# State-space phase: placement of the per-group table and input loads in the software pipeline over channel groups

A Trainium2 kernel in Tile, reviewed for correctness before it was run.

## The reference

~~~python
import numpy as np
import jax
import jax.numpy as jnp
def _softmax(x, axis=-1):
    return jax.nn.softmax(x, axis=axis)
def _gelu(x):
    return jax.nn.gelu(x, approximate=True)
def _silu(x):
    return jax.nn.silu(x)
def _sigmoid(x):
    return jax.nn.sigmoid(x)
def _layernorm(x, axis=-1, eps=1e-05):
    m = jnp.mean(x, axis=axis, keepdims=True)
    v = jnp.var(x, axis=axis, keepdims=True)
    return (x - m) / jnp.sqrt(v + eps)
def _scatter_add(tgt, idx, src, axis=0):
    return tgt.at[idx].add(src)
def _segment_sum(src, seg, n):
    return jax.ops.segment_sum(src, seg, n)
kernel_name = 'mk_xattn_ffn_d1_seqx_r2_69ca5d'
def setup_inputs(seed: int=0):
    np.random.seed(seed)
    _w = jnp.asarray
    def _rec_inputs():
        import jax
        import jax.numpy as jnp
        _rk = jax.random.key(seed)
        x = 7.22e-05 + 1 * jax.random.normal(jax.random.fold_in(_rk, 1), (1, 4096, 512), jnp.float32)
        _lenS = 4096 - jax.random.randint(jax.random.fold_in(_rk, 7), (1,), 0, max(1, 4096 // 4) + 1, jnp.int32)
        _lenS2 = 3202 - jax.random.randint(jax.random.fold_in(_rk, 8), (1,), 0, max(1, 3202 // 4) + 1, jnp.int32)
        _ctx_768P = jax.random.normal(jax.random.fold_in(_rk, 11), (1, 16, 384), jnp.float32)
        _ctx_768c = jax.random.dirichlet(jax.random.fold_in(_rk, 511), 0.3 * jnp.ones((16,), jnp.float32), (1, 3202))
        _ctx_768t = jnp.einsum('bsk,bkd->bsd', _ctx_768c, _ctx_768P)
        _ctx_768t = _ctx_768t * jax.lax.rsqrt(jnp.mean(jnp.square(_ctx_768t)) + 1e-12) * 0.953939
        ctx_768 = 3.88148e-05 + 0.999967 * (_ctx_768t + 0.3 * jax.random.normal(jax.random.fold_in(_rk, 611), (1, 3202, 384), jnp.float32))
        _validS = jnp.arange(4096)[None, :] < _lenS[:, None]
        _validS2 = jnp.arange(3202)[None, :] < _lenS2[:, None]
        _causal = jnp.tril(jnp.ones((4096, 4096), dtype=bool))
        mask_BxS_bf1 = jnp.ones((1, 4096), dtype=bool)
        mask_BxS2_bf1 = jnp.ones((1, 3202), dtype=bool)
        return (x, ctx_768, mask_BxS_bf1, mask_BxS2_bf1)
    x, ctx_768, mask_BxS_bf1, mask_BxS2_bf1 = _rec_inputs()
    def _L0_xattn_setup():
        import jax, jax.numpy as jnp
        import numpy as np
        B, T, DT, G, DV = (16, 256, 512, 288, 384)
        H, DH = (4, 32)
        INNER = H * DH
        HID = 4 * DT
        N_STATE = 64
        K_TOP = 32
        def layernorm(x, g, b, eps=1e-05):
            m = x.mean(-1, keepdims=True)
            v = x.var(-1, keepdims=True)
            return (x - m) * jax.lax.rsqrt(v + eps) * g + b
        def s4d(x, log_dt, A_re, A_im, C_re, C_im, D_skip):
            Bb, L, D = x.shape
            dt = jnp.exp(log_dt)
            A = A_re + 1j * A_im
            C = C_re + 1j * C_im
            dtA = dt[:, None] * A
            dC = C * (jnp.exp(dtA) - 1.0) / A
            powers = jnp.exp(dtA[:, :, None] * jnp.arange(L))
            K = 2.0 * jnp.einsum('dn,dnl->dl', dC, powers).real
            n = 2 * L
            Kf = jnp.fft.rfft(K, n=n, axis=-1)
            xf = jnp.fft.rfft(x, n=n, axis=1)
            y = jnp.fft.irfft(xf * Kf.T[None], n=n, axis=1)[:, :L]
            return y + x * D_skip
        key = jax.random.key(seed)
        ks = jax.random.split(key, 16)
        s = 0.02
        inp = {'x_text': jax.random.normal(ks[0], (B, T, DT), jnp.float32), 'x_vision': jax.random.normal(ks[1], (B, G, DV), jnp.float32), 'text_mask': jnp.ones((B, T), bool), 'vision_mask': jnp.ones((B, G), bool), 'Wq': jax.random.normal(ks[2], (DT, INNER), jnp.float32) * s, 'Wk': jax.random.normal(ks[3], (DV, INNER), jnp.float32) * s, 'Wv': jax.random.normal(ks[4], (DV, DT), jnp.float32) * s, 'W_film_in': jax.random.normal(ks[5], (DT, 2 * DT), jnp.float32) * s, 'b_film_in': jnp.zeros((2 * DT,), jnp.float32), 'W_film_out': jax.random.normal(ks[6], (DT, 2 * DT), jnp.float32) * s, 'b_film_out': jnp.zeros((2 * DT,), jnp.float32), 'g_norm_in': jnp.ones((DT,), jnp.float32), 'b_norm_in': jnp.zeros((DT,), jnp.float32), 'g_norm_out': jnp.ones((DT,), jnp.float32), 'b_norm_out': jnp.zeros((DT,), jnp.float32), 'g_ffn': jnp.ones((DT,), jnp.float32), 'b_ffn': jnp.zeros((DT,), jnp.float32), 'W1': jax.random.normal(ks[7], (DT, HID), jnp.float32) * s, 'b1': jnp.zeros((HID,), jnp.float32), 'W2': jax.random.normal(ks[8], (HID, DT), jnp.float32) * s, 'b2': jnp.zeros((DT,), jnp.float32), 'log_dt': jnp.log(0.001) + jax.random.uniform(ks[9], (DT,), jnp.float32) * (jnp.log(0.1) - jnp.log(0.001)), 'A_re': -0.5 * jnp.ones((DT, N_STATE), jnp.float32), 'A_im': jnp.tile(jnp.pi * jnp.arange(N_STATE, dtype=jnp.float32), (DT, 1)), 'C_re': jax.random.normal(ks[10], (DT, N_STATE), jnp.float32) * 0.5 ** 0.5, 'C_im': jax.random.normal(ks[11], (DT, N_STATE), jnp.float32) * 0.5 ** 0.5, 'D_skip': jax.random.normal(ks[12], (DT,), jnp.float32), 'mod_gate': jnp.array(0.5, jnp.float32)}
        return inp
    _L0_xattn_all = _L0_xattn_setup()
    _L0_xattn_in = {k: v for k, v in _L0_xattn_all.items() if k in ('Wq', 'Wk', 'Wv', 'W_film_in', 'b_film_in', 'W_film_out', 'b_film_out', 'g_norm_in', 'b_norm_in', 'g_norm_out', 'b_norm_out', 'g_ffn', 'b_ffn', 'W1', 'b1', 'W2', 'b2', 'log_dt', 'A_re', 'A_im', 'C_re', 'C_im', 'D_skip', 'mod_gate')}
    del _L0_xattn_all
    def _L0_ffn_setup():
        import jax, jax.numpy as jnp
        import numpy as np
        B, S, D_MODEL, D_HIDDEN = (4, 1024, 512, 2048)
        def act_quant(x):
            scale = 127.0 / jnp.clip(jnp.max(jnp.abs(x), axis=-1, keepdims=True), 1e-05)
            return jnp.clip(jnp.round(x * scale), -128, 127) / scale
        def weight_quant(w):
            scale = 1.0 / jnp.clip(jnp.mean(jnp.abs(w)), 1e-05)
            return jnp.clip(jnp.round(w * scale), -1, 1) / scale
        def bit_linear(x, w):
            xq = x + jax.lax.stop_gradient(act_quant(x) - x)
            wq = w + jax.lax.stop_gradient(weight_quant(w) - w)
            return jnp.einsum('bsd,hd->bsh', xq, wq)
        def depthwise_conv1d(x_bcl, w, b):
            y = jax.lax.conv_general_dilated(x_bcl, w, window_strides=(1,), padding=[(1, 1)], dimension_numbers=('NCH', 'OIH', 'NCH'), feature_group_count=x_bcl.shape[1])
            return y + b[None, :, None]
        key = jax.random.key(seed)
        ks = jax.random.split(key, 5)
        lim1 = 1.0 / np.sqrt(D_MODEL)
        lim2 = 1.0 / np.sqrt(D_HIDDEN)
        limc = 1.0 / np.sqrt(3.0)
        return {'x': jax.random.normal(ks[0], (B, S, D_MODEL), dtype=jnp.float32), 'w1': jax.random.uniform(ks[1], (D_HIDDEN, D_MODEL), jnp.float32, -lim1, lim1), 'conv_w': jax.random.uniform(ks[2], (D_HIDDEN, 1, 3), jnp.float32, -limc, limc), 'conv_b': jax.random.uniform(ks[3], (D_HIDDEN,), jnp.float32, -limc, limc), 'w2': jax.random.uniform(ks[4], (D_MODEL, D_HIDDEN), jnp.float32, -lim2, lim2)}
    _L0_ffn_all = _L0_ffn_setup()
    _L0_ffn_in = {k: v for k, v in _L0_ffn_all.items() if k in ('w1', 'conv_w', 'conv_b', 'w2')}
    del _L0_ffn_all
    return {'x': x, 'ctx_768': ctx_768, 'mask_BxS_bf1': mask_BxS_bf1, 'mask_BxS2_bf1': mask_BxS2_bf1, 'L0_xattn_Wq': _L0_xattn_in['Wq'], 'L0_xattn_Wk': _L0_xattn_in['Wk'], 'L0_xattn_Wv': _L0_xattn_in['Wv'], 'L0_xattn_W_film_in': _L0_xattn_in['W_film_in'], 'L0_xattn_b_film_in': _L0_xattn_in['b_film_in'], 'L0_xattn_W_film_out': _L0_xattn_in['W_film_out'], 'L0_xattn_b_film_out': _L0_xattn_in['b_film_out'], 'L0_xattn_g_norm_in': _L0_xattn_in['g_norm_in'], 'L0_xattn_b_norm_in': _L0_xattn_in['b_norm_in'], 'L0_xattn_g_norm_out': _L0_xattn_in['g_norm_out'], 'L0_xattn_b_norm_out': _L0_xattn_in['b_norm_out'], 'L0_xattn_g_ffn': _L0_xattn_in['g_ffn'], 'L0_xattn_b_ffn': _L0_xattn_in['b_ffn'], 'L0_xattn_W1': _L0_xattn_in['W1'], 'L0_xattn_b1': _L0_xattn_in['b1'], 'L0_xattn_W2': _L0_xattn_in['W2'], 'L0_xattn_b2': _L0_xattn_in['b2'], 'L0_xattn_log_dt': _L0_xattn_in['log_dt'], 'L0_xattn_A_re': _L0_xattn_in['A_re'], 'L0_xattn_A_im': _L0_xattn_in['A_im'], 'L0_xattn_C_re': _L0_xattn_in['C_re'], 'L0_xattn_C_im': _L0_xattn_in['C_im'], 'L0_xattn_D_skip': _L0_xattn_in['D_skip'], 'L0_xattn_mod_gate': _L0_xattn_in['mod_gate'], 'L0_ffn_w1': _L0_ffn_in['w1'], 'L0_ffn_conv_w': _L0_ffn_in['conv_w'], 'L0_ffn_conv_b': _L0_ffn_in['conv_b'], 'L0_ffn_w2': _L0_ffn_in['w2']}
def reference(x, ctx_768, mask_BxS_bf1, mask_BxS2_bf1, L0_xattn_Wq, L0_xattn_Wk, L0_xattn_Wv, L0_xattn_W_film_in, L0_xattn_b_film_in, L0_xattn_W_film_out, L0_xattn_b_film_out, L0_xattn_g_norm_in, L0_xattn_b_norm_in, L0_xattn_g_norm_out, L0_xattn_b_norm_out, L0_xattn_g_ffn, L0_xattn_b_ffn, L0_xattn_W1, L0_xattn_b1, L0_xattn_W2, L0_xattn_b2, L0_xattn_log_dt, L0_xattn_A_re, L0_xattn_A_im, L0_xattn_C_re, L0_xattn_C_im, L0_xattn_D_skip, L0_xattn_mod_gate, L0_ffn_w1, L0_ffn_conv_w, L0_ffn_conv_b, L0_ffn_w2):
    import jax
    import jax.numpy as jnp
    def _L0_xattn_ref(x_text, x_vision, text_mask, vision_mask, Wq, Wk, Wv, W_film_in, b_film_in, W_film_out, b_film_out, g_norm_in, b_norm_in, g_norm_out, b_norm_out, g_ffn, b_ffn, W1, b1, W2, b2, log_dt, A_re, A_im, C_re, C_im, D_skip, mod_gate):
        import jax, jax.numpy as jnp
        import numpy as np
        B, T, DT, G, DV = (16, 256, 512, 288, 384)
        H, DH = (4, 32)
        INNER = H * DH
        HID = 4 * DT
        N_STATE = 64
        K_TOP = 32
        def layernorm(x, g, b, eps=1e-05):
            m = x.mean(-1, keepdims=True)
            v = x.var(-1, keepdims=True)
            return (x - m) * jax.lax.rsqrt(v + eps) * g + b
        def s4d(x, log_dt, A_re, A_im, C_re, C_im, D_skip):
            Bb, L, D = x.shape
            dt = jnp.exp(log_dt)
            A = A_re + 1j * A_im
            C = C_re + 1j * C_im
            dtA = dt[:, None] * A
            dC = C * (jnp.exp(dtA) - 1.0) / A
            powers = jnp.exp(dtA[:, :, None] * jnp.arange(L))
            K = 2.0 * jnp.einsum('dn,dnl->dl', dC, powers).real
            n = 2 * L
            Kf = jnp.fft.rfft(K, n=n, axis=-1)
            xf = jnp.fft.rfft(x, n=n, axis=1)
            y = jnp.fft.irfft(xf * Kf.T[None], n=n, axis=1)[:, :L]
            return y + x * D_skip
        Bb, Tt, D = x_text.shape
        Gg = x_vision.shape[1]
        Q = (x_text @ Wq).reshape(Bb, Tt, H, DH)
        K = (x_vision @ Wk).reshape(Bb, Gg, H, DH)
        scores = jnp.einsum('bthd,bghd->bhtg', Q, K) / np.sqrt(DH).astype(np.float32)
        scores = jnp.where(vision_mask[:, None, None, :], scores, -jnp.inf)
        topv, topi = jax.lax.top_k(scores, K_TOP)
        probs = jax.nn.softmax(topv, axis=-1)
        bi = jnp.arange(Bb)[:, None, None, None]
        hi = jnp.arange(H)[None, :, None, None]
        ti = jnp.arange(Tt)[None, None, :, None]
        attn = jnp.zeros_like(scores).at[bi, hi, ti, topi].set(probs)
        attn_mean = attn.mean(axis=1)
        V = x_vision @ Wv
        c_t = jnp.einsum('btg,bgd->btd', attn_mean, V)
        c_t = c_t * text_mask[..., None]
        x = layernorm(x_text, g_norm_in, b_norm_in)
        scale_in, shift_in = jnp.split(c_t @ W_film_in + b_film_in, 2, axis=-1)
        x = x * (1.0 + mod_gate * scale_in) + mod_gate * shift_in
        y = s4d(x, log_dt, A_re, A_im, C_re, C_im, D_skip)
        scale_out, shift_out = jnp.split(c_t @ W_film_out + b_film_out, 2, axis=-1)
        y = y * (1.0 + mod_gate * scale_out) + mod_gate * shift_out
        xt = x_text + y
        h = layernorm(xt, g_ffn, b_ffn)
        h = jax.nn.gelu(h @ W1 + b1, approximate=False) @ W2 + b2
        xt = xt + h
        return layernorm(xt, g_norm_out, b_norm_out)
    def _L0_ffn_ref(x, w1, conv_w, conv_b, w2):
        import jax, jax.numpy as jnp
        import numpy as np
        B, S, D_MODEL, D_HIDDEN = (4, 1024, 512, 2048)
        def act_quant(x):
            scale = 127.0 / jnp.clip(jnp.max(jnp.abs(x), axis=-1, keepdims=True), 1e-05)
            return jnp.clip(jnp.round(x * scale), -128, 127) / scale
        def weight_quant(w):
            scale = 1.0 / jnp.clip(jnp.mean(jnp.abs(w)), 1e-05)
            return jnp.clip(jnp.round(w * scale), -1, 1) / scale
        def bit_linear(x, w):
            xq = x + jax.lax.stop_gradient(act_quant(x) - x)
            wq = w + jax.lax.stop_gradient(weight_quant(w) - w)
            return jnp.einsum('bsd,hd->bsh', xq, wq)
        def depthwise_conv1d(x_bcl, w, b):
            y = jax.lax.conv_general_dilated(x_bcl, w, window_strides=(1,), padding=[(1, 1)], dimension_numbers=('NCH', 'OIH', 'NCH'), feature_group_count=x_bcl.shape[1])
            return y + b[None, :, None]
        h = bit_linear(x, w1)
        h = depthwise_conv1d(h.transpose(0, 2, 1), conv_w, conv_b)
        h = h.transpose(0, 2, 1)
        h = jax.nn.silu(h)
        return bit_linear(h, w2)
    x = x + _L0_xattn_ref(_layernorm(x, axis=-1), ctx_768, mask_BxS_bf1, mask_BxS2_bf1, L0_xattn_Wq, L0_xattn_Wk, L0_xattn_Wv, L0_xattn_W_film_in, L0_xattn_b_film_in, L0_xattn_W_film_out, L0_xattn_b_film_out, L0_xattn_g_norm_in, L0_xattn_b_norm_in, L0_xattn_g_norm_out, L0_xattn_b_norm_out, L0_xattn_g_ffn, L0_xattn_b_ffn, L0_xattn_W1, L0_xattn_b1, L0_xattn_W2, L0_xattn_b2, L0_xattn_log_dt, L0_xattn_A_re, L0_xattn_A_im, L0_xattn_C_re, L0_xattn_C_im, L0_xattn_D_skip, L0_xattn_mod_gate)
    x = x + _L0_ffn_ref(_layernorm(x, axis=-1), L0_ffn_w1, L0_ffn_conv_w, L0_ffn_conv_b, L0_ffn_w2)
    return x
_drawn_inputs = setup_inputs
def setup_inputs(seed=0):
    import zlib
    import numpy as np
    out = dict(_drawn_inputs(seed))
    spreads = {'L0_xattn_b_film_in': (0.0, 0.1),
     'L0_xattn_b_film_out': (0.0, 0.277),
     'L0_xattn_g_norm_in': (1.0, 0.2),
     'L0_xattn_b_norm_in': (0.0, 0.1),
     'L0_xattn_g_norm_out': (1.0, 0.2),
     'L0_xattn_b_norm_out': (0.0, 0.1),
     'L0_xattn_g_ffn': (1.0, 0.6),
     'L0_xattn_b_ffn': (0.0, 0.8),
     'L0_xattn_b1': (0.0, 0.523),
     'L0_xattn_b2': (0.0, 0.283),
     'L0_xattn_A_re': (-0.5, 0.2)}
    factors = {}
    for name, (base, spread) in spreads.items():
        noise = np.random.default_rng([zlib.crc32(name.encode()), seed]).standard_normal(out[name].shape)
        drawn = base * np.exp(spread * noise) if base else spread * noise
        out[name] = jnp.asarray(drawn.astype(out[name].dtype))
    for name, factor in factors.items():
        out[name] = (out[name] * factor).astype(out[name].dtype)
    return out
~~~

## The kernel before

This version deadlocked:

~~~text
DeadlockException: Deadlock detected!
Tile tab_17145 (needed by I-17146, InstDMACopy from kernel.py::939) is waiting for a slot of tag 'tab' (without tag= or offset=, a tile's tag is its name) of pool 's_tab' (bufs=3); all of that tag's slots are held by tab_16193, tab_16310, tab_16634.
If the tiles on a line above must be live at the same time, raise bufs= for their tag or give some of them another tag.
  line 1714, in kernel: with tile.TileContext(nc) as tc:
~~~

Parts that the change does not touch are left out, as marked.

~~~python
import math
from contextlib import ExitStack
import numpy as np
import concourse.bass as bass
import concourse.tile as tile
from concourse import mybir
from concourse.masks import make_identity
F32 = mybir.dt.float32
BF16 = mybir.dt.bfloat16
I32 = mybir.dt.int32
U8 = mybir.dt.uint8
AF = mybir.ActivationFunctionType
ALU = mybir.AluOpType
AX = mybir.AxisListType
PSUM = bass.MemoryType.PSUM
DRAM = bass.MemoryType.DRAM
P = 128
T = 4096
NT = T // P
D = 512
ND = D // P
G = 3202
NG = 26
DV = 384
NDV = DV // P
H = 4
DH = 32
KTOP = 32
HID = 2048
NH = HID // P
NS = 64
EPS = 1e-5
QSCALE = 1.0 / math.sqrt(DH)
MAGIC = 12582912.0
NEG_MASK = -1e30
NEG_TAKEN = -3e38
TWO_PI_A = 6.28125
TWO_PI_B = 0.0019340515136718750
TWO_PI_C = 2.0 * math.pi - TWO_PI_A - TWO_PI_B
LN2_A = 0.693359375
LN2_B = math.log(2.0) - LN2_A
class Env:
    def __init__(self, tc, ctx):
        self.tc = tc
        self.nc = nc = tc.nc
        c = self.c = ctx.enter_context(tc.tile_pool(name="const", bufs=1, reuse_waits="tile"))
        self.ident = c.tile([P, P], F32, name="ident")
        make_identity(nc, self.ident)
        self.ones = c.tile([P, P], F32, name="ones")
        nc.gpsimd.memset(self.ones, 1.0)
        self.mhalf = c.tile([P, 1], F32, name="mhalf")
        nc.gpsimd.memset(self.mhalf, -0.5)
        self.mone = c.tile([P, 1], F32, name="mone")
        nc.gpsimd.memset(self.mone, -1.0)
        self.stats = c.tile([P, NT, 2], F32, name="stats")
    def norm_stats(self, pool, x, mean_rstd):
        nc = self.nc
        st = pool.tile([P, 6], F32, name="bn_st")
        nc.vector.bn_stats(out=st, in_=x)
        mv = pool.tile([P, 2], F32, name="bn_mv")
        nc.vector.bn_aggr(out=mv, in_=st)
        ve = pool.tile([P, 1], F32, name="bn_ve")
# ... lines 63 to 71 left out
def attention_general(env, io, x1r, film_out):
    tc, nc, ident = env.tc, env.nc, env.ident
    with ExitStack() as ctx:
        wp = ctx.enter_context(tc.tile_pool(name="a_const", bufs=1, reuse_waits="tile"))
        kT = wp.tile([P, G], F32, name="kT")
        ctxn = wp.tile([P, NG, DV], F32, name="ctxn")
        wvf = wp.tile([P, NDV, 4 * D], F32, name="wvf")
        wq = wp.tile([P, ND, P], F32, name="wq")
        g_in = wp.tile([P, D], F32, name="g_in")
        b_in = wp.tile([P, D], F32, name="b_in")
        rev = wp.tile([P, P], F32, name="rev")
        maskrow = wp.tile([P, G], BF16, name="maskrow")
        ones_bf = wp.tile([P, P], BF16, name="ones_bf")
        bias = wp.tile([P, D], F32, name="bias")
        pick = wp.tile([P, 4, P], F32, name="pick")
        csc = wp.tile([P, NT], F32, name="csc")
# ... lines 88 to 93 left out
        with tc.tile_pool(name="a_setup", bufs=1, reuse_waits="tile") as sp, tc.tile_pool(
            name="a_setup_ps", bufs=3, space=PSUM, reuse_waits="tile") as pp:
            ctxT = sp.tile([P, NDV, G], F32, name="ctxT")
            wk = sp.tile([P, NDV, P], F32, name="wk")
# ... lines 98 to 100 left out
            vm = sp.tile([P, G], U8, name="vm")
# ... lines 102 to 110 left out
            for n0 in range(0, G, 512):
                n = min(512, G - n0)
                ps = pp.tile([P, 512], F32, name="ps_setup")
# ... lines 114 to 119 left out
            wvT = sp.tile([P, ND, DV], F32, name="wvT")
            nc.sync.dma_start(wvT, io["WvT"].rearrange("(c p) v -> p c v", p=P))
            for f, name in enumerate(("W_film_in", "W_film_out")):
                wf = sp.tile([P, ND, 2 * D], F32, name=f"wf{f}")
                nc.sync.dma_start(wf, io[name].rearrange("(c p) m -> p c m", p=P))
                for v in range(NDV):
                    for n in range(2):
                        ps = pp.tile([P, 512], F32, name="ps_setup")
# ... lines 128 to 134 left out
            gate = sp.tile([P, 1], F32, name="gate")
# ... lines 136 to 146 left out
            tm = sp.tile([P, NT], U8, name="tm")
# ... lines 148 to 155 left out
        with (
            tc.tile_pool(name="a_s", bufs=5, reuse_waits="tile") as bp,
            tc.tile_pool(name="a_w", bufs=1, reuse_waits="tile") as bw,
            tc.tile_pool(name="a_at", bufs=1, reuse_waits="tile") as ap_,
            tc.tile_pool(name="a_sm", bufs=2, reuse_waits="tile") as sm,
            tc.tile_pool(name="a_ps_s", bufs=2, space=PSUM, reuse_waits="tile") as ps_s,
            tc.tile_pool(name="a_ps_t", bufs=2, space=PSUM, reuse_waits="tile") as ps_t,
            tc.tile_pool(name="a_ps_o", bufs=2, space=PSUM, reuse_waits="tile") as ps_o,
        ):
            qT, x1h, aTs = {}, {}, {}
            def prologue(i):
                xt = sm.tile([P, D], F32, name="xt")
# ... lines 168 to 170 left out
                pt = ps_t.tile([P, ND, P], F32, name="pt")
                for c in range(ND):
                    nc.tensor.transpose(pt[:, c, :], xt[:, c * P : (c + 1) * P], ident)
                xlT = ap_.tile([P, ND, P], F32, name="xlT")
                nc.scalar.copy(xlT, pt)
                pq = ps_t.tile([P, ND, P], F32, name="pt")
# ... lines 177 to 180 left out
                qT[i] = sm.tile([P, P], F32, name="qT")
                nc.scalar.copy(qT[i], pq[:, 0, :])
                mr = sm.tile([P, 2], F32, name="mr_in")
                env.norm_stats(sm, xt, mr)
                x1h[i] = sm.tile([P, D], F32, name="x1h")
# ... lines 186 to 188 left out
            def scores(i, h):
                s = bp.tile([P, NG * P], F32, name="s")
# ... lines 191 to 193 left out
                for n0 in range(0, G, 1024):
                    n = min(1024, G - n0)
                    ps = ps_s.tile([P, 1024], F32, name="ps")
# ... lines 197 to 204 left out
            def topk(s):
                w = bw.tile([P, G], F32, name="w")
                m8 = sm.tile([P, KTOP], F32, name="m8")
                nm = sm.tile([P, 1], F32, name="nm")
# ... lines 209 to 222 left out
                z = sm.tile([P, 1], F32, name="z")
                e8 = sm.tile([P, KTOP], F32, name="e8")
                nc.scalar.activation(e8, m8, AF.Exp, bias=nm, accum_out=z)
                rz = sm.tile([P, 1], F32, name="rz")
                nc.gpsimd.tensor_tensor(rz, z, env.mone, ALU.pow)
                dg = sm.tile([P, P], F32, name="dg", bufs=4)
                nc.scalar.activation(dg, ident, AF.Copy, scale=rz)
                return s, dg
            def transpose_heads(i, first, heads):
                if first:
                    aTs[i] = ap_.tile([P, NG, P], F32, name="aT")
                for c0 in range(0, NG, 4):
                    n = min(4, NG - c0)
                    pt = ps_t.tile([P, ND, P], F32, name="pt")
# ... lines 237 to 247 left out
            def epilogue(i):
                aT = aTs.pop(i)
                pa = ps_o.tile([P, D], F32, name="po")
# ... lines 251 to 254 left out
                ac = ap_.tile([P, DV], F32, name="ac")
                nc.scalar.activation(ac, pa[:, :DV], AF.Copy, scale=csc[:, i : i + 1])
                pt = ps_t.tile([P, ND, P], F32, name="pt")
                for c in range(NDV):
                    nc.tensor.transpose(pt[:, c, :], ac[:, c * P : (c + 1) * P], ident)
                acT = ap_.tile([P, NDV, P], F32, name="acT")
                nc.scalar.copy(acT, pt[:, :NDV, :])
                x1 = ap_.tile([P, D], F32, name="x1")
                for q in range(4):
                    po = ps_o.tile([P, D], F32, name="po")
# ... lines 265 to 274 left out
                    else:
                        fo = ap_.tile([P, D], F32, name="fo")
# ... lines 277 to 280 left out
                po = ps_o.tile([P, D], F32, name="po")
                nc.tensor.matmul(po, rev, x1, start=True, stop=True)
                xr = ap_.tile([P, D], F32, name="xr")
# ... lines 284 to 301 left out
GW = 801
GP4 = 4 * GW
NCH = 36
CHW = GP4 // NCH
CW = 124
TINY = 2.0**-90
HALVES = ((0, 401), (401, 400))
TABLE_SLOTS = [NT * H + k for k in (0, 1, 3, 4)]
def attention(env, io, x1r, film_out, missed, masked, tabs):
    tc, nc, ident = env.tc, env.nc, env.ident
    with ExitStack() as ctx:
        wp = ctx.enter_context(tc.tile_pool(name="f_const", bufs=1, reuse_waits="tile"))
        kT = wp.tile([P, H, GW], F32, name="kT")
        ctxn = wp.tile([P, NG, DV], F32, name="ctxn")
        wvf = wp.tile([P, NDV, 4 * D], F32, name="wvf")
        wq = wp.tile([P, ND, P], F32, name="wq")
        rev = wp.tile([P, P], F32, name="rev")
        ones_bf = wp.tile([3, P], BF16, name="ones_bf")
        bias = wp.tile([3, 4 * D], BF16, name="bias")
        csc = wp.tile([P, NT], F32, name="csc")
# ... lines 322 to 332 left out
        ps_s = ctx.enter_context(tc.tile_pool(name="f_ps_s", bufs=2, space=PSUM, reuse_waits="tile"))
        ps_t = ctx.enter_context(tc.tile_pool(name="f_ps_t", bufs=2, space=PSUM, reuse_waits="tile"))
        ps_o = ctx.enter_context(tc.tile_pool(name="f_ps_o", bufs=2, space=PSUM, reuse_waits="tile"))
        dram = ctx.enter_context(tc.tile_pool(name="f_dram", bufs=2, space=DRAM))
        sm = ctx.enter_context(tc.tile_pool(name="f_sm", bufs=2, reuse_waits="tile"))
# ... lines 338 to 344 left out
        def keys(sp):
            ctxT = sp.tile([P, NDV, GP4], F32, name="ctxT")
            wk = sp.tile([P, NDV, P], F32, name="wk")
# ... lines 348 to 351 left out
            def product(h, half):
                c0, n = HALVES[half]
                ps = ps_o.tile([P, D], F32, name="po")
# ... lines 355 to 363 left out
        def small_inputs(sp):
            n = G // 26
            vm = sp.tile([P, 26], U8, name="vm")
# ... lines 367 to 371 left out
            gate = sp.tile([P, 1], F32, name="gate")
            nc.sync.dma_start(gate, row_broadcast(io["mod_gate"], 1))
            tm = sp.tile([P, NT], U8, name="tm")
            nc.sync.dma_start(tm, io["tmask"])
            nc.vector.tensor_scalar(csc, tm, gate, 1.0 / H, ALU.mult, ALU.mult)
            gb = sp.tile([P, 2, 4], F32, name="gb")
            for k, name in enumerate(("g_norm_in", "b_norm_in")):
                nc.sync.dma_start(gb[:, k, :], io[name].rearrange("(p r) -> p r", r=4))
            bf = sp.tile([P, 4, 4], F32, name="bf")
# ... lines 381 to 388 left out
            t = sp.tile([P, 4], F32, name="t_b")
# ... lines 390 to 392 left out
            b3 = sp.tile([P, 3, 4, 4], BF16, name="b3")
            bd = dram.tile([3, 4 * D], BF16, name="bd", bufs=1)
# ... lines 395 to 402 left out
        def values(sp):
            g_in = sp.tile([P, D], F32, name="g_in")
            b_in = sp.tile([P, D], F32, name="b_in")
            nc.sync.dma_start(g_in, row_broadcast(io["g_norm_in"], D))
            nc.sync.dma_start(b_in, row_broadcast(io["b_norm_in"], D))
            wvT = sp.tile([P, ND, DV], F32, name="wvT")
            nc.sync.dma_start(wvT, io["WvT"].rearrange("(c p) v -> p c v", p=P))
            wfs = []
            def load(q):
                f, n = divmod(q, 2)
                wf = sp.tile([P, ND, D], F32, name="wf", bufs=2)
# ... lines 414 to 418 left out
            for q in range(2):
                load(q)
            def part(q, v):
                ps = ps_o.tile([P, D], F32, name="po")
# ... lines 423 to 428 left out
                if v == NDV - 1 and q < 2:
                    load(q + 2)
                if q == 1:
                    scale, shift = wvf[:, v, :D], wvf[:, v, D : 2 * D]
                    t = sp.tile([P, D], F32, name="t_in")
# ... lines 434 to 442 left out
        def pt_tile():
            return ps_t.tile([P, ND, P], F32, name="pt")
        def load_x(i, name):
            xt = xts[name, i] = sm.tile([P, D], F32, name=name)
            nc.sync.dma_start(xt, io["x"][i * P : (i + 1) * P, :])
        def stats_of(i):
            env.norm_stats(sm, xts["xt", i], env.stats[:, i, :])
            st = env.stats[:, i, :]
            nb = xns[i] = sm.tile([P, 1], F32, name="nb")
# ... lines 452 to 457 left out
        def queries_a(i):
# ... lines 459 to 462 left out
            xlT = pts["q", i] = sm.tile([P, ND, P], F32, name="xlT", bufs=1)
            nc.scalar.copy(xlT, pt)
        def queries_b(i):
# ... lines 466 to 471 left out
            q1 = sm.tile([P, P], F32, name="q1", bufs=1)
            nc.scalar.copy(q1, pq[:, 0, :])
            qd = dram.tile([P, P], F32, name="qd")
            nc.sync.dma_start(qd, q1)
            qT[i] = sm.tile([P, H, P], F32, name="qT")
# ... lines 477 to 481 left out
        def half_scores(k, half):
# ... lines 483 to 485 left out
            if half == 0:
                s_of[k] = s_pool[0].tile([P, GP4], F32, name="s")
            sq = s_of[k].rearrange("p (j g) -> p j g", j=4)
            c0, n = HALVES[half]
            for j0 in (0, 2):
                ps = ps_s.tile([P, 2, 512], F32, name="ps")
# ... lines 492 to 500 left out
        def threshold(k):
            i, h = divmod(k, H)
            s = s_of[k]
            cand = sm.tile([P, 8, NCH], F32, name="cand")
# ... lines 505 to 512 left out
            if h == 0:
                m8s[i] = sm.tile([P, H, KTOP], F32, name="m8")
            m8 = m8s[i][:, h, :]
            nm = nms[k] = sm.tile([P, 1], F32, name="nm")
            for r in range(0, KTOP, 8):
# ... lines 518 to 520 left out
                if r + 8 < KTOP:
                    w = sm.tile([P, 3 * NCH + 8], F32, name="w")
# ... lines 523 to 531 left out
        def log_sum(k):
# ... lines 533 to 536 left out
            z = sm.tile([P, 1], F32, name="z")
            e8 = sm.tile([P, KTOP], F32, name="e8")
# ... lines 539 to 541 left out
            y = sm.tile([P, 1], F32, name="y")
            nc.scalar.activation(y, z, AF.Ln, scale=math.exp(-1.0))
            ey = sm.tile([P, 1], F32, name="ey")
            nc.scalar.activation(ey, y, AF.Exp, bias=env.mone, scale=-1.0)
            nz = sm.tile([P, 1], F32, name="nz")
            nc.gpsimd.tensor_scalar(nz, z, -1.0, 0.0, ALU.mult, ALU.add)
            lb = lbs[k] = sm.tile([P, 2], F32, name="lb")
# ... lines 549 to 566 left out
        def transposed(i, g):
# ... lines 568 to 570 left out
            if g == 0:
                aTs[i] = at_pool[0].tile([P, NG, P], F32, name="aT")
# ... lines 573 to 585 left out
        def weighted(i, g):
            if not 0 <= i < NT:
                return
            if g == 0:
                pas[i] = ps_o.tile([P, D], F32, name="po")
# ... lines 591 to 596 left out
            if 4 * g + 4 >= NG:
                del aTs[i]
                ac = pts["ac", i] = at_pool[0].tile([P, DV], F32, name="ac")
                nc.scalar.activation(ac, pas.pop(i)[:, :DV], AF.Copy, scale=csc[:, i : i + 1])
        def turned(i):
# ... lines 602 to 605 left out
            acTs[i] = at_pool[0].tile([P, NDV, P], F32, name="acT")
            nc.scalar.copy(acTs[i], pt[:, :NDV, :])
        def film(i, q):
            if not 0 <= i < NT:
                return
            po = ps_o.tile([P, D], F32, name="po")
# ... lines 612 to 619 left out
            if q % 2 == 0:
                fs[i, q // 2] = at_pool[0].tile([P, 2, D], F32, name=f"f{q // 2}")
# ... lines 622 to 628 left out
        def input_norm(i):
            cr = x1s["cr", i] = sm.tile([P, 3], F32, name="cr")
# ... lines 631 to 645 left out
        def reverse(i):
            po = ps_o.tile([P, D], F32, name="po")
            nc.tensor.matmul(po, rev, x1s.pop(i), start=True, stop=True)
            xr = at_pool[0].tile([P, D], F32, name="xr")
            nc.scalar.copy(xr, po)
            nc.sync.dma_start(x1r[i * P : (i + 1) * P, :], xr)
        def slot(i, h):
# ... lines 653 to 659 left out
            if h == 0:
# ... lines 661 to 669 left out
                if back:
                    load_x(j, "xu")
                    input_norm(j)
                film(j, 1)
            elif h == 1:
                if i + 2 < NT:
                    load_x(i + 2, "xt")
                softmax(k - 1, 0)
                film(j, 2)
# ... lines 679 to 712 left out
        for i in range(2):
            load_x(i, "xt")
            if i == 0:
                nc.sync.dma_start(wq, io["Wq"].rearrange("(c p) m -> p c m", p=P))
        with tc.tile_pool(name="f_setup", bufs=1, reuse_waits="tile") as sp:
# ... lines 718 to 727 left out
        s_pool = [ctx.enter_context(tc.tile_pool(name="f_s", bufs=6, reuse_waits="tile"))]
        sp2 = setup2.enter_context(tc.tile_pool(name="f_setup2", bufs=1, reuse_waits="tile"))
# ... lines 730 to 733 left out
        for k in range((NT + 2) * H):
            if k == H:
                setup2.close()
                at_pool.append(
                    ctx.enter_context(tc.tile_pool(name="f_at", bufs=1, reuse_waits="tile"))
                )
            slot(*divmod(k, H))
            if k == NT * H:
                flat = [s_pool[0].tile([P, GP4], F32, name="s") for _ in range(2)]
# ... lines 743 to 752 left out
NPAIR = D // 2
NSB = 16
NGRP = 8
GP = NPAIR // NGRP
GC = 2 * GP
LEVELS = 7
BLK = 4
NBL = NT // BLK
T_CHUNK = 3 * LEVELS
T_OUT = T_CHUNK + 3 * BLK
T_IN = T_OUT + 3
NTAB = T_IN + 2
# ... lines 765 to 908 left out
def state_space(env, io, tabs, x1r, yT):
    tc, nc, ident = env.tc, env.nc, env.ident
    with ExitStack() as ctx:
        def pool(name, bufs, **kw):
            return ctx.enter_context(tc.tile_pool(name=name, bufs=bufs, reuse_waits="tile", **kw))
        kd = ctx.enter_context(tc.tile_pool(name="s_kd", bufs=1, space=DRAM)).tile(
# ... lines 915 to 933 left out
        def temp(n):
            t = tmp.tile([P, 1024], F32, name="tmp")
            return t[:, :n]
        def load(g):
            tab[g] = tabp.tile([P, NTAB, GP], F32, name="tab")
# ... lines 939 to 941 left out
        def load_x(g):
            xg[g] = xgp.tile([P, NT, GC], F32, name="xg")
# ... lines 944 to 946 left out
        def powers(g, k):
            q = slice(k * NSB, (k + 1) * NSB)
            pt = pts[g, k] = pw.tile([P, NSB, 2, P], F32, name="pt")
# ... lines 950 to 984 left out
        def turn(g, u):
            if u == 0:
                ht[g] = two.tile([P, NT, 2, GP], F32, name="ht")
                nc.gpsimd.memset(ht[g][:, 0:2, :, :], 0.0)
            bt = bts[g, u] = two.tile([P, 4, 2, P], F32, name="bt")
            for p in range(0, 4, 2):
                ps = ps_t.tile([P, 2, 2, P], F32, name="ps_t")
# ... lines 992 to 998 left out
        def chunk(g, u):
            bt = bts.pop((g, u))
            pu = ps_u.tile([P, 4, 2, 2, NT], F32, name="ps_u")
            for p in range(4):
                c0 = 2 * (4 * u + p)
                rhs = xg[g][:, :, c0 : c0 + 2].rearrange("p a c -> p c a")
                for ri in range(2):
                    nc.tensor.matmul(pu[:, p, ri, :, :], bt[:, p, ri, :], rhs, start=True, stop=True)
            for half in range(2):
                r = slice(64 * half, 64 * half + 64)
                for ri in range(2):
                    nc.scalar.copy(
                        ht[g][r, 1:, ri, 4 * u : 4 * u + 4],
                        pu[r, :, ri, half, : NT - 1].rearrange("p q a -> p a q"),
                    )
        def times(g, h, k):
            n = h.shape[1]
            sh = [P, n, 2, GP]
            t = T_CHUNK + 3 * (k - 1)
            t1, t2 = (
                temp(n * 2 * GP).rearrange("p (n r q) -> p n r q", n=n, r=2) for _ in range(2)
            )
            wr = tab[g][:, t, :].unsqueeze(1).unsqueeze(1).to_broadcast(sh)
            mul(t1, h, wr)
            mul(t2, h, tab[g][:, t + 1 : t + 3, :].unsqueeze(1).to_broadcast(sh))
            add(t1, t1, t2[:, :, ::-1, :])
            return t1
        def by_block(g, i, b0, b1):
            b0, b1, i = b0 + i // BLK, b1 + i // BLK, i % BLK
            return ht[g].rearrange("p (b i) r q -> p i b r q", i=BLK)[:, i, b0:b1]
        def scan_inside(g):
            for i in range(1, BLK):
                n = NBL if i + 1 < BLK else NBL - 1
                to = by_block(g, i + 1, 0, n)
                add(to, to, times(g, by_block(g, i, 0, n), 1))
        def scan_over(g):
            for b in range(1, NBL - 1):
                to = by_block(g, 0, b + 1, b + 2)
                add(to, to, times(g, by_block(g, 0, b, b + 1), BLK))
        def scan_into(g):
            first = by_block(g, 0, 1, NBL)
            for i in range(1, BLK):
                to = by_block(g, i, 1, NBL)
                add(to, to, times(g, first, i))
        def outputs(g):
            for a in range(0, NT, NT // 2):
                h = ht[g][:, a : a + NT // 2, :, :]
                sh = [P, NT // 2, 2, GP]
                z, t = (
                    temp(NT * GP).rearrange("p (a r q) -> p a r q", r=2, q=GP) for _ in range(2)
                )
                mul(z, h, tab[g][:, T_OUT : T_OUT + 2, :].unsqueeze(1).to_broadcast(sh))
                mul(t, h, tab[g][:, T_OUT + 2, :].unsqueeze(1).unsqueeze(1).to_broadcast(sh))
                add(z, z, t[:, :, ::-1, :])
                if a == 0:
                    nc.gpsimd.tensor_copy(z[:, 0, :, :], tab[g][:, T_IN : T_IN + 2, :])
                for half in range(2):
                    r = slice(64 * half, 64 * half + 64)
                    nc.scalar.copy(
                        sz[r, :, half, a : a + NT // 2, :], z[r].rearrange("p a r q -> p r a q")
                    )
        def between(g, u):
            py = ps_y.tile([P, 4, P], F32, name="ps_y")
            for p in range(8):
                q = 8 * u + p
                r0 = 64 * (p % 2)
                for ri in range(2):
                    nc.tensor.matmul(
                        py[r0 : r0 + 64, p // 2, :],
                        sz[:, ri, :, :, q].rearrange("p h a -> p (h a)"),
                        pts[g, q // NSB][:, q % NSB, ri, :], start=(ri == 0), stop=(ri == 1),
                    )
            y = yg[g, u] = ygp.tile([P, 4, P], F32, name="yg")
            nc.scalar.copy(y, py)
            q4 = slice((g * GP + 8 * u) // 2, (g * GP + 8 * u) // 2 + 4)
            nc.gpsimd.tensor_add(y[:, :, 0], y[:, :, 0], dskip[:, q4])
            for m in range(4):
                nc.sync.dma_start(
                    kd.rearrange("(q m) l -> m q l", m=4)[m : m + 1, q4, P - 1 : 2 * P - 1],
                    y[32 * m : 32 * m + 1, :, :],
                )
        def load_k(g, u):
            c0 = g * GC + 16 * u
            for v in range(2):
                hk[g, u, v] = two.tile([P, 8, P], F32, name="hk")
                nc.sync.dma_start(
                    hk[g, u, v],
                    bass.AP(
                        kd.tensor, kd.offset + (c0 + 8 * v) * 2 * P, [[1, P], [2 * P, 8], [1, P]]
                    ),
                )
        def inside(g, u):
            py = phs[g, u] = ps_h.tile([P, 4, P], F32, name="ps_h")
            for c in range(16):
                r = slice(32 * (c % 4), 32 * (c % 4) + 32)
                nc.tensor.matmul(
                    py[r, c // 4, :], xg[g][:, :, 16 * u + c], hk[g, u, c // 8][:, c % 8, :],
                    start=True, stop=True,
                )
        def store(g, u):
            y = yg.pop((g, u))
            nc.vector.scalar_tensor_tensor(y, y, later, phs.pop((g, u)), ALU.mult, ALU.add)
            c0 = g * GC + 16 * u
            nc.sync.dma_start(
                bass.AP(yT.tensor, yT.offset + c0 * T, [[P, P], [4 * T, 4], [1, P]]), y
            )
        later = one.tile([P, 1], F32, name="later")
        dskip = one.tile([P, NPAIR // 2], F32, name="dskip")
        sz = one.tile([P, 2, 2, NT, GP], F32, name="sz")
        load(0)
        nc.sync.dma_start(dskip, io["D_skip"])
        nc.gpsimd.memset(later, 1.0)
        for m in range(4):
            nc.gpsimd.memset(later[32 * m : 32 * m + 1, :], 0.0)
        def zeros():
            nc.gpsimd.memset(sz[:64, :, 1, :, :], 0.0)
            nc.gpsimd.memset(sz[64:, :, 0, :, :], 0.0)
            zero = ygp.tile([P, 4, P], F32, name="yg")
            nc.gpsimd.memset(zero, 0.0)
            nc.sync.dma_start(
                kd.rearrange("(c p) l -> p c l", p=P)[:, :, : P - 1], zero[:, :, : P - 1]
            )
        def round_(g):
            n1, n2, back = 0 <= g + 1 < NGRP, g + 2 < NGRP, 0 <= g - 1 < NGRP
            now = 0 <= g < NGRP
            if g + 3 < NGRP:
                load(g + 3)
            if n2:
                load_x(g + 2)
            if now:
                scan_inside(g)
            if n1:
                top_sum(g + 1, 1)
                turn(g + 1, 0)
                turn(g + 1, 1)
                chunk(g + 1, 0)
                turn(g + 1, 2)
                chunk(g + 1, 1)
            if back:
                inside(g - 1, 0)
                store(g - 1, 0)
            if now:
                scan_over(g)
            for u in range(1, 4):
                if n1:
                    turn(g + 1, u + 2)
                    chunk(g + 1, u + 1)
                if back:
                    load_k(g - 1, u)
                    inside(g - 1, u)
                if u == 1 and now:
                    scan_into(g)
                if back and u < 3:
                    store(g - 1, u)
            if now:
                outputs(g)
            if back:
                store(g - 1, 3)
            if n1:
                turn(g + 1, 6)
                chunk(g + 1, 5)
                turn(g + 1, 7)
                chunk(g + 1, 6)
                chunk(g + 1, 7)
            if n2:
                powers(g + 2, 0)
                top(g + 2, 0)
            if now:
                for u in range(4):
                    between(g, u)
                load_k(g, 0)
                for k in range(2):
                    del pts[g, k]
            if n2:
                powers(g + 2, 1)
                top_sum(g + 2, 0)
                top(g + 2, 1)
        load(1)
        for g in range(-2, NGRP + 1):
            round_(g)
            if g == -2:
                zeros()
def quant_scales(nc, pool, mx, shape):
    inv = pool.tile(shape, F32, name="q_inv")
    sc = pool.tile(shape, F32, name="q_sc")
    nc.vector.tensor_scalar(mx, mx, 1e-5, None, ALU.max)
    nc.vector.reciprocal(sc, mx)
    nc.vector.tensor_scalar(sc, sc, 127.0, None, ALU.mult)
    nc.vector.tensor_scalar(inv, mx, 1.0 / 127.0, None, ALU.mult)
    return inv, sc
def round_clip(nc, out, x, hi, lo):
    nc.vector.tensor_scalar(x, x, MAGIC + hi, MAGIC + lo, ALU.min, ALU.max)
    nc.vector.tensor_scalar(out, x, -MAGIC, None, ALU.add)
TB = 2
NBLK = NT // TB
W = TB * P
BITS = [(0, P)] + [(P + W * j, W) for j in range(NBLK - 1)] + [(T - P, P)]
ALONE = (NBLK - 1, NBLK)
BIT_SLOT = 12
def feed_forwards(env, io, film_out, yT, x2, xq, dq, undo, out):
    tc, nc, ident = env.tc, env.nc, env.ident
    with ExitStack() as ctx:
        def pool(name, bufs, **kw):
            return ctx.enter_context(tc.tile_pool(name=name, bufs=bufs, reuse_waits="tile", **kw))
        wp = pool("b_w", 1)
        w1 = wp.tile([P, ND, HID], F32, name="w1")
        w2 = wp.tile([P, NH, D], F32, name="w2")
        b1 = wp.tile([P, NH], F32, name="b1")
        b2 = wp.tile([P, D], F32, name="b2")
        gf = wp.tile([P, ND], F32, name="gf")
        bf = wp.tile([P, ND], F32, name="bf")
        go = wp.tile([P, D], F32, name="go")
        bo = wp.tile([P, D], F32, name="bo")
        ident_bf = wp.tile([P, P], BF16, name="ident_bf")
        w1q = wp.tile([P, ND, HID], BF16, name="w1q")
        w2q = wp.tile([P, NH, D], BF16, name="w2q")
        cw = wp.tile([P, NH, 3], F32, name="cw")
        cb = wp.tile([P, NH], F32, name="cb")
        part = wp.tile([P, 16], F32, name="part")
        one = pool("b_one", 1)
        two = pool("b_two", 2)
        keep = pool("b_keep", 4)
        gsp = pool("b_g", 4)
        cvp = pool("b_cv", 12)
        aqp = pool("b_aq", NH // 2)
        ps_h = pool("b_ps_h", 2, space=PSUM)
        ps_o = pool("b_ps_o", 2, space=PSUM)
        ps_b = pool("b_ps_b", 2, space=PSUM)
        ps_p = pool("b_ps_p", 1, space=PSUM)
        ps_t = pool("b_ps_t", 1, space=PSUM)
        et = mybir.EngineType
        ctx.enter_context(
            tc.manual_schedule(engines={et.PE, et.Activation, et.DVE, et.Pool, et.SP})
        )
        xts, yts, fts, rs, mrs, hTs, pts, gs, pos, xrs, ts, xbs = ({} for _ in range(12))
        bit = {}
        def pt_tile():
            return ps_t.tile([P, ND, P], F32, name="pt")
        def load_front(i):
            rows = slice(i * P, (i + 1) * P)
            yts[i] = one.tile([P, ND, P], F32, name="yt")
            nc.sync.dma_start(yts[i], yT.rearrange("(c p) t -> p c t", p=P)[:, :, rows])
            xts[i] = one.tile([P, D], F32, name="xt")
            nc.sync.dma_start(xts[i], io["x"][rows, :])
            fts[i] = one.tile([P, 2 * D], F32, name="ft")
            nc.sync.dma_start(fts[i], film_out[rows, :])
        def front_a(i):
            rs[i] = keep.tile([P, D], F32, name="r")
            env.normalize(rs[i], xts.pop(i), env.stats[:, i, :])
            nc.gpsimd.tensor_add(rs[i], rs[i], fts[i][:, D:])
            pt = pts[i] = pt_tile()
            for c in range(ND):
                nc.tensor.transpose(pt[:, c, :], yts[i][:, c, :], ident)
        def front_b(i):
            yf, r = yts.pop(i).rearrange("p c d -> p (c d)"), rs[i]
            nc.vector.tensor_mul(yf, pts.pop(i).rearrange("p c d -> p (c d)"), fts[i][:, :D])
            nc.vector.tensor_add(r, r, yf)
            mrs[i] = two.tile([P, 2], F32, name="mr")
            env.norm_stats(two, r, mrs[i])
        def front_c(i):
            env.normalize(fts[i][:, :D], rs[i], mrs.pop(i))
        def front_t(i):
            hn = fts.pop(i)[:, :D]
            pt = pts[i] = pt_tile()
            for c in range(ND):
                nc.tensor.transpose(pt[:, c, :], hn[:, c * P : (c + 1) * P], ident)
        def front_d(i):
            b, k = divmod(i, TB)
            if k == 0:
                hTs[b] = two.tile([P, ND, W], F32, name="hT")
            pt = pts.pop(i)
            for c in range(ND):
                nc.scalar.activation(
                    hTs[b][:, c, k * P : (k + 1) * P], pt[:, c, :], AF.Identity,
                    bias=bf[:, c : c + 1], scale=gf[:, c : c + 1],
                )
            nc.gpsimd.tensor_add(rs[i], rs[i], b2)
        def hidden(b, c):
            ph = ps_h.tile([P, D], F32, name="ph")
            for d in range(ND):
                nc.tensor.matmul(
                    ph[:, :W], w1[:, d, c * P : (c + 1) * P], hTs[b][:, d, :],
                    start=(d == 0), stop=(d == ND - 1),
                )
            gs[b, c] = gsp.tile([P, W], F32, name="gt")
            nc.scalar.activation(gs[b, c], ph[:, :W], AF.Gelu, bias=b1[:, c : c + 1])
        def output(b, c):
            for k in range(TB):
                if c == 0:
                    pos[b * TB + k] = ps_o.tile([P, D], F32, name="po")
                nc.tensor.matmul(
                    pos[b * TB + k], gs[b, c][:, k * P : (k + 1) * P], w2[:, c, :],
                    start=(c == 0), stop=(c == NH - 1),
                )
            del gs[b, c]
        def load_back(i):
            xrs[i] = two.tile([P, D], F32, name="xr")
            nc.sync.dma_start(xrs[i], io["x"][i * P : (i + 1) * P, :])
        def back_0(i):
            nc.gpsimd.tensor_add(xrs[i], xrs[i], bo)
        def back_a(i):
            t = ts[i] = two.tile([P, D], F32, name="t")
            nc.vector.tensor_add(t, pos.pop(i), rs.pop(i))
            mrs[i] = two.tile([P, 2], F32, name="mr_o")
# ... lines 1303 to 1306 left out
        def back_c(i):
# ... lines 1308 to 1310 left out
            mrs[i] = two.tile([P, 2], F32, name="mr_2")
            env.norm_stats(two, t, mrs[i])
        def back_d(i):
            rows = slice(i * P, (i + 1) * P)
            xl = one.tile([P, D], F32, name="xl")
            env.normalize(xl, ts.pop(i), mrs.pop(i))
            mx = two.tile([P, 1], F32, name="mx")
# ... lines 1318 to 1321 left out
            xbs[i] = two.tile([P, D], BF16, name="xb")
# ... lines 1323 to 1331 left out
        def back_f(i):
            xbT = two.tile([P, ND, P], BF16, name="xbT")
# ... lines 1334 to 1337 left out
        def ternary(j, u):
            src, dst = (io["w1T"], w1q) if j == 0 else (io["w2T"], w2q)
            m = src.shape[1] // D
            def load(k):
                f = bit["f", j, k] = cvp.tile([P, 2, W], F32, name="cv")
# ... lines 1343 to 1347 left out
            if u == 0:
                for k in range(4):
                    load(k)
            if u + 4 < 32:
                load(u + 4)
            f = bit.pop(("f", j, u)).rearrange("p k t -> p (k t)")
            if u < 16:
# ... lines 1355 to 1357 left out
                if u == 15:
                    tot = two.tile([P, 1], F32, name="tot")
                    nc.vector.tensor_reduce(tot, part, axis=AX.X, op=ALU.add)
                    bit["tot"] = tot
            else:
                if u == 16:
# ... lines 1364 to 1369 left out
                    bit["sc"] = two.tile([P, 1], F32, name="sc")
# ... lines 1371 to 1374 left out
        def bit_load(j):
# ... lines 1376 to 1379 left out
            xw = bit["xw", j] = two.tile([P, ND, W + 2], BF16, name="xw")
            sx = bit["sx", j] = two.tile([P, W + 2], F32, name="sx")
# ... lines 1382 to 1394 left out
        def bit_hidden(j, c):
            n = BITS[j][1]
            ph = bit["ph", j, c] = ps_b.tile([P, D], F32, name="pb")
# ... lines 1398 to 1402 left out
        def bit_middle(j, c):
# ... lines 1404 to 1406 left out
            if c % 2 == 0:
                bit["cv", j, c // 2] = cvp.tile([P, 2, W], F32, name="cv")
# ... lines 1409 to 1419 left out
        def bit_tanh(j, p):
            n = BITS[j][1]
            th = bit["th", j, p] = two.tile([P, 2, W], F32, name="th")
# ... lines 1423 to 1427 left out
        def bit_act(j, p):
# ... lines 1429 to 1432 left out
            if p == 0:
                bit["big", j] = two.tile([P, W], F32, name="big")
# ... lines 1435 to 1447 left out
        def bit_scales(j):
            nt = BITS[j][1] // P
            pt = bit.pop(("pt", j))
            mx = two.tile([P, 2], F32, name="mx2")
# ... lines 1452 to 1454 left out
            sc = two.tile([P, 2], F32, name="sc2")
            nc.vector.reciprocal(sc[:, :nt], mx[:, :nt])
            dgs = bit["dg", j] = []
            for k in range(nt):
                dgs.append(two.tile([P, P], F32, name="dg"))
                nc.vector.tensor_scalar(dgs[k], ident, sc[:, k : k + 1], 127.0, ALU.mult, ALU.mult)
            inv = bit["inv", j] = two.tile([P, 2], F32, name="inv2")
# ... lines 1462 to 1468 left out
        def bit_scb(j):
            n = BITS[j][1]
            scb = bit["scb", j] = two.tile([P, W], F32, name="scb")
# ... lines 1472 to 1479 left out
        def bit_round(j, p):
# ... lines 1481 to 1483 left out
            aq = bit["aq", j, p] = aqp.tile([P, 2, W], BF16, name="aq")
            nc.scalar.activation(aq[:, :, :n], cv, AF.Copy, bias=-MAGIC)
        def bit_output(j, k, q):
            if q == 0:
                bit["po", j, k] = ps_p.tile([P, D], F32, name="pp")
# ... lines 1489 to 1493 left out
        def bit_reload(j, k):
            t = BITS[j][0] + k * P
            xo = bit["xo", j, k] = two.tile([P, D], F32, name="xo")
# ... lines 1497 to 1504 left out
        def front(g, step):
            b, s = divmod(g, NH)
            for k, first in ((0, 4), (1, 10)):
                i = (b + 1) * TB + k
                if not 0 <= i < NT:
                    continue
                if step == "load" and s == first - 3:
                    load_front(i)
                if step == "evict" and s == first + 4:
# ... lines 1514 to 1520 left out
        def slot(g):
# ... lines 1522 to 1524 left out
            if now and s == 14:
                for i in (b * TB + 1, b * TB):
                    load_back(i)
            front(g, "load")
            us = []
            for j in range(len(BITS)):
# ... lines 1531 to 1630 left out
def block_kernel(tc, io, out):
    with ExitStack() as ctx:
        env = Env(tc, ctx)
        env.n_tiles = NT
        dp = ctx.enter_context(tc.tile_pool(name="scratch", bufs=1, space=DRAM))
        x1r = dp.tile([T, D], F32, name="x1r")
        film_out = dp.tile([T, 2 * D], F32, name="film_out")
        tabs = dp.tile([NTAB, P, NPAIR], F32, name="tabs")
        yT = dp.tile([D, T], F32, name="yT")
        x2 = dp.tile([T, D], F32, name="x2")
        xq = dp.tile([D, T], BF16, name="xq")
        dq = dp.tile([T], F32, name="dq")
        undo = env.c.tile([P, 2], F32, name="undo")
# ... lines 1644 to 1646 left out
        bad = env.c.tile([P, 1], I32, name="bad")
        with tc.tile_pool(name="flags", bufs=1, reuse_waits="tile") as fp:
            missed = fp.tile([P, NT * H], F32, name="missed")
            masked = fp.tile([P, 1], F32, name="masked")
# ... lines 1651 to 1658 left out
def unlike(env, missed, masked, bad):
    tc, nc = env.tc, env.nc
    with tc.tile_pool(name="un", bufs=1, reuse_waits="tile") as sp, tc.tile_pool(
        name="un_ps", bufs=1, space=PSUM, reuse_waits="tile") as pp:
        f = sp.tile([P, NT * H], F32, name="f")
        n = sp.tile([P, 1], F32, name="n")
# ... lines 1665 to 1668 left out
        ps = pp.tile([P, 1], F32, name="ps_un")
# ... lines 1670 to 1702 left out
def kernel(**inputs):
# ... lines 1704 to 1707 left out
    for name, a in laid_out(inputs).items():
        arrays[f"in_{name}"] = a
        io[name] = nc.dram_tensor(
            f"in_{name}", a.shape, mybir.dt.from_np(a.dtype), kind="ExternalInput"
        ).ap()
    out = nc.dram_tensor("out_x", (T, D), F32, kind="ExternalOutput").ap()
# ... lines 1714 to 1718 left out
~~~

## The change

The state-space phase walks eight channel groups in a software pipeline in which group g+2 builds powers, g+1 forms chunk inputs, g scans and g-1 finishes. The change issues the table load for group g+3 and the input load for group g+2 after `outputs(g)`, where the tables of group g and the input of group g-1 have had their last reader. Three table slots then suffice for the whole pipeline. The separate `load(1)` before the loop goes away, because round -2 already loads that group.

~~~diff
--- before.py
+++ after.py
@@ -1120,12 +1120,8 @@
             )
         def round_(g):
             n1, n2, back = 0 <= g + 1 < NGRP, g + 2 < NGRP, 0 <= g - 1 < NGRP
             now = 0 <= g < NGRP
-            if g + 3 < NGRP:
-                load(g + 3)
-            if n2:
-                load_x(g + 2)
             if now:
                 scan_inside(g)
             if n1:
                 top_sum(g + 1, 1)
@@ -1151,8 +1147,12 @@
                 if back and u < 3:
                     store(g - 1, u)
             if now:
                 outputs(g)
+            if g + 3 < NGRP:
+                load(g + 3)
+            if n2:
+                load_x(g + 2)
             if back:
                 store(g - 1, 3)
             if n1:
                 turn(g + 1, 6)
@@ -1172,9 +1172,8 @@
             if n2:
                 powers(g + 2, 1)
                 top_sum(g + 2, 0)
                 top(g + 2, 1)
-        load(1)
         for g in range(-2, NGRP + 1):
             round_(g)
             if g == -2:
                 zeros()
~~~

## The check

The check is the build for the chip, then a run in the instruction-level simulator with its race detector on. The run must end, and the outputs must be finite and agree with the reference within bounds. The ways it can end:

A. it passes
B. a data race: two accesses to the same memory (SBUF, PSUM or DRAM) that nothing orders, a PSUM bank conflict among them
C. a semaphore race: a wait that different increments can meet, or an increment or clear that is not ordered with a wait and can change what the wait sees
D. deadlock or hang: instructions wait on each other for ever, whether the build finds the cycle, the simulator stops, or the run times out
E. NaN or inf turns up in an output or on the way
F. wrong values: finite, but they differ from the reference by more than the check allows
G. a read of memory that was never written or still holds another tile's data, or an access out of bounds
H. the build refuses the kernel: no space, an operand or instruction that the hardware rules do not allow, or a check of the builder such as low-precision accumulation
I. the chip stops the program with an error

## The review, before the run

**What the earlier deadlock shows.** The ids of the held tiles are 16193, 16310 and 16634, and 17145 waits. The gaps are 117, 324 and 511. Counting tiles and instructions makes 511 fit round 0:
- the 324 of round -1;
- about 87 for the three scans and `outputs`;
- four `between` calls at 24 ids each;
- four ids for `load_k`.

So the blocked tile is `load(4)` at the top of round 1, and the holders are the tables of groups 1, 2 and 3. The cycle was:
- SP stood at `load(4)`, so `load_k(0, 1)` behind it could not issue.
- `inside(0, 1)` and `store(0, 1)` therefore waited, and DVE never reached `outputs(1)`, which frees table 1.

This only closes if SP runs in program order. Group 0's table was freed although `tab[0]` stays in the dict, so a slot is released after its last access, not when Python drops the object.

**Tables after the change (3 slots).** In round g, `load(g + 3)` follows `outputs(g)`. The readers of `tab[g]` in view are `times` in the scans and `outputs`, including the Pool copy of `T_IN`; all precede the load. Groups g+1 and g+2 hold two slots and the load takes the third. `outputs(g)` needs only SP work already issued: `load_k(g-1, 0..3)` and the earlier stores.

**Coverage of loads.** `load(0)` precedes the loop, and rounds -2 to 4 load groups 1 to 7. `powers(g + 2, 0)` in round g uses a table loaded in round g-1, or by `load(0)` for round -2. Removing `load(1)` leaves no missing key, since round -2 still loads group 1 before `powers(1, 0)` in round -1. `load_x` covers 0 to 7 in rounds -2 to 5, and `chunk(g+1, ·)` in round g reads the input loaded in round g-1.

**`xg` slots.** At `load_x(g + 2)`, groups g and g+1 are live, and group g-1 had its last read in `inside(g - 1, 3)` just above. Three slots are needed. The pool size is not shown. However, the old kernel passed `load_x(2)` in round 0 with groups 0 and 1 live and got on to `load(4)`, so there are at least three.

**Other slots in rounds with `back` set**, which the old build never completed:
- `hk`: each `load_k` takes two tiles, and the previous pair is consumed by the preceding `inside`. Two slots suffice.
- `ps_h`: `store(u-1)` precedes `inside(u)` for every u. One slot suffices.
- `yg`: four tiles are live from `between(g)` to `store(g)`, and `store(g - 1, 3)` still precedes `between(g, 0)`. Round 0 got past `between(0, 3)`, so there are at least four.
- `bt`: at most two are live, since `turn(u+2)` follows `chunk(u)`.
- `ht`: group g-1 is finished before `turn(g + 1, 0)`.
- `pt`: same order as in round 0, which completed. PE alone releases these in `between`.

**Ordering of data.** Tile orders the moved loads against the readers of the old slot. `kd` is written at columns 127 to 254 and zeroed at 0 to 126. The hand-built read reaches p+l = 254 at most, so column 255 is never read. Rows of group g are disjoint from those read for g-1.

**PSUM.** `ps_u` and `ps_y` tiles are exactly 2 KiB. Each `between` accumulation pair finishes before another start on the same quadrants. `store` has one PSUM operand.

**Numerics.** With `BLK=4`, `scan_inside`, `scan_over` (b = 1..6) and `scan_into` give h[n+1] = W·h[n] + U[n] with h[0] = 0. `later` masks rows 32m, where `T_IN` yields the convolution kernel. The change moves no arithmetic.

**Least trusted place.** Rounds 1 to 8 have not been scheduled in this form. The hand-built APs on `kd` and `yT` rely on Tile tracking them as accesses to those tiles. The feed-forward phase follows and could hide a separate fault behind the old build stop.

Chances: A 74%, B 5%, C 1%, D 8%, E 1%, F 6%, G 2%, H 2%, I 1%.

Forecast: A

## The result

The version passed the check. It also gave the right result on a Trainium2 chip.

## Why

**What the earlier run decides.** The earlier build stopped on a slot of tag 'tab' (bufs=3). The ids of holders and waiter are 117, 324 and 511 apart. The last gap can be counted out as round 0, taking one instruction per `mul` or `add`, whose bodies are left out:
- the three scans: 18 + 36 + 18 ids;
- `outputs`: 15;
- four calls of `between`: 96;
- `load_k(0, 0)`: 4.

That makes 187, and 511 − 187 = 324, which is the gap before it. Rounds -1 and 0 share the rest of their body, because `back` is false and `n1` and `n2` are true in both. So the waiter is `load(4)` at the top of round 1, and the holders are the tables of groups 1, 2 and 3.

**Waiter and holder in code order.** In the old round 1, `load(4)` came first. The last visible reader of group 1's table, `outputs(1)`, came later in the same round, after `load_k(0, 1)`, `inside(0, 1)` and `store(0, 1)`. The load waited for the slot that `outputs(1)` would free. If `load` issues its transfer on SP (that line is left out) and SP kept code order, `load_k(0, 1)` was stuck behind that load. If the arithmetic of `outputs` shares DVE with the `scalar_tensor_tensor` of `store`, and DVE kept code order too, `outputs(1)` was stuck behind `store(0, 1)`. On those conditions the cycle closes.

**Why three table slots now hold.** `load(g + 3)` stands after `outputs(g)`. At that point groups g+1 and g+2 own two slots, and group g's visible readers all stand earlier in the code. Every `load_k(g - 1, u)` of the round already stands ahead of the load, so nothing visible that `outputs(g)` needs is queued behind it. The later SP work, the transfer of `store(g - 1, 3)`, the traffic of `between` and `load_k(g, 0)`, comes after `outputs(g)` anyway.

**No load comes too late.** `powers(g + 2, 0)` in round g reads a table loaded in round g-1, or by `load(0)` for round -2. `chunk(g + 1, u)` reads an input loaded in round g-1. Rounds -2 to 4 load tables 1 to 7, and rounds -2 to 5 load inputs 0 to 7.

**The input tiles.** `load_x(g + 2)` now follows `inside(g - 1, 3)`, the last visible reader of group g-1's input, so three slots are enough. At the top of the round four groups would have been wanted, because `inside(g - 1, u)` was still to come. Moving only the table load would have left that demand. If `xgp` has three slots, the same kind of cycle could follow (not run; its size is left out).

**The removed `load(1)`.** The old code loaded group 1 twice, before the loop and again in round -2. The spare tile had no visible reader, and the old build got past it as far as `load(4)`. Removing it saves a transfer; on the reading above, the move is what removes the cycle. Neither half of the change was run alone.

**A slip that could break it.** Placing `load(g + 3)` ahead of the `for u in range(1, 4)` loop puts it before `load_k(g - 1, 1)` again. For those two that is the order of the build that failed; this placement was not run.

**Numbers.** No arithmetic changed. Tile orders a load into a reused slot after the old readers. The run with the race detector was clean, and the result was right on the chip.

**Not settled.** The engine of `mul` and `add`, the queue on which `load` and `load_x` issue, the scheduling mode of this phase and the sizes of the other pools are in lines left out. The count fixes the waiter and the holders; the links between them are inferred.

## On a chip

A simulator pass alone need not cover the PSUM state an earlier kernel leaves behind: the Trainium skill's PSUM page says the `has_written` bits persist across executes and model loads within a process. The state-space matmuls that are printed begin their groups with `start=True` or `start=(ri == 0)`, and this version also gave the right result on a Trainium2 chip. Whether the chip run began from other leftover bits is not shown.

## The review in hindsight

The forecast was right. The deciding step was to turn the id gaps of the deadlock report into a loop trip ("the blocked tile is `load(4)` at the top of round 1"). It then checked that in the new order "`outputs(g)` needs only SP work already issued". The slot counts for `xg` and `yg` used round 0 of the failed build as evidence for pool sizes that are not printed, which is sound if SP kept code order; those for `hk`, `ps_h` and `bt` came from counting live tiles.

Three small flaws remain. "DVE never reached `outputs(1)`" takes for granted that the scan arithmetic runs on DVE. The visible code of this phase shows only `store` on `nc.vector`, and the review put a condition on SP's order but none on this. "SP stood at `load(4)`" likewise takes for granted the queue of `load`, whose transfer line is left out. It also treated the removed `load(1)` only as a question of missing keys. It did not spell out that the old code allocated group 1's table twice before round -1; its list of holders leaves that spare tile out only by implication. None of these points changes the letter.

## What to carry to other kernels

When a prefetch into a rotating pool deadlocks, find the last reader of the oldest live tile and check whether anything it needs is queued behind the prefetch on the same engine. If so, moving the prefetch after that reader can cure it without another buffer, provided the first use of the new tile is still later. Recount every pool whose load moves, and check that each group is loaded once before its first reader. The id gaps in a deadlock report can be counted against the loop body to learn which trip is stuck.
